# A change to a kernel

A Trainium2 kernel in raw Bass. Each change is traced through the code before it is run; then its result is given, and at the end why.

## The inputs

From the reference program:

~~~python
kernel_name = 'mk_gps_d1_gnn_r32_a1e355'
~~~

The reference program's inputs, by name, type and shape:

~~~text
x: float32 [3125, 256]
src: int32 [50000]
dst: int32 [50000]
edge_weight: float32 [50000]
L0_gnn_W: float32 [512, 256]
L0_gnn_b: float32 [256]
L0_mix_w_qkv: float32 [768, 256, 5]
L0_mix_bn_gamma: float32 [768]
L0_mix_bn_beta: float32 [768]
L0_mix_w_dw: float32 [768, 1, 5]
L0_mix_w_pw: float32 [768, 32, 1]
L0_mix_w_res: float32 [256, 512, 1]
L0_mix_b_res: float32 [256]
L0_ffn_Wr: float32 [256, 8]
L0_ffn_br: float32 [8]
L0_ffn_ln_g: float32 [8, 256]
L0_ffn_ln_b: float32 [8, 256]
L0_ffn_W1: float32 [8, 256, 1024]
L0_ffn_b1: float32 [8, 1024]
L0_ffn_W2: float32 [8, 1024, 256]
L0_ffn_b2: float32 [8, 256]
~~~

## The kernel

This version passes the check below. Parts that the changes do not touch are left out, as marked.

~~~python
from contextlib import ExitStack
import numpy as np
import concourse.bass as bass
from concourse import mybir
ALU = mybir.AluOpType
ACT = mybir.ActivationFunctionType
AX = mybir.AxisListType.X
F32 = mybir.dt.float32
BF16 = mybir.dt.bfloat16
F16 = mybir.dt.float16
I32 = mybir.dt.int32
I16 = mybir.dt.int16
ds = bass.ds
N, C, E = 3125, 256, 50000
T = 125
NT = N // T
EC = E // T
KC = 20
# ... lines 19 to 26 stand in the diff
assert NK * KC == EC and KG <= 128
GM = (EC * T + NT * (GE - 1)) // GE
EB = -(-GM // BG)
SB = -(-GM // EG)
EU = SB + NT - 1
EN = 2 * EU
UP = 228
RS = 8
RL = 3
BQ = 100
assert SB <= 2 * BQ and EU <= UP and UP % 12 == 0
SPARE = 2 * BQ * EG
MID = float(KG * GE // 2)
Q3 = 768
OC = Q3 // 128
NG = 16
TC = 500
NE, H = 8, 1024
TB = (2 * N + NE * 127) // 128
# ... lines 46 to 49 left out
WIDE = 6
# ... lines 51 to 53 left out
SR = 8
# ... lines 55 to 67 left out
MAXNORM = float(np.float32(1.0 - 1e-5))
REACH = float(np.arctanh(np.float64(MAXNORM)))
# ... lines 70 to 92 left out
def build(nc, io):
    with ExitStack() as ctx:
        def sb(name, shape, dt=F32):
            return ctx.enter_context(nc.sbuf_tensor(name, shape, dt))
        def sem(name):
            return ctx.enter_context(nc.semaphore(name))
        A = sb("arena_a", [128, OC * N])
        CC = sb("arena_c", [128, NT * C + 2 * N + GR * C])
        D = sb("arena_d", [128, 4 * H])
        ED = sb("arena_e", [128, 4 * H])
        X = sb("x", [128, NT, C])
# ... lines 104 to 109 left out
        def cutter(area):
            at = [0]
            def cut(n, dt=F32):
                a = area[:, at[0]:at[0] + n]
                at[0] += n
                return a if dt == F32 else a.bitcast(dt)
            return cut
        HC = A[:, :].rearrange("p (j n) -> p j n", j=OC)
# ... lines 118 to 120 left out
        S = CC[:, 0:2 * N]
        HT = S.rearrange("p (k n) -> p k n", k=2)
        R = CC[:, NT * C + 2 * N:]
        ring = R.rearrange("p (g c) -> p g c", g=GR)
        W2 = CC[:, 0:NE * 8 * C].rearrange("p (e k c) -> p e k c", e=NE, k=8)
        cut = cutter(small)
# ... lines 127 to 135 left out
        bcol = cut(2)
        b1T = cut(8 * NE).rearrange("p (j e) -> p j e", j=8)
        b1c = [cut(8) for _ in range(2)]
        ones3 = cut(64, BF16)
        (rstd, s1, nrm, sq_h, sq_s, cc_, epsc, o2, f2, tmpa, tmpb, tmpc, wgt1, wgt2, scl, hbias, rs1,
         root) = [cut(NT)[0:T, :] for _ in range(18)]
        stats = cut(NT * 6)[0:T, :].rearrange("p (t k) -> p t k", t=NT)
        mean_, var_ = [cut(NT)[0:T, :] for _ in range(2)]
        prod = A[0:T, 0:NT * EC // 2].bitcast(F16).rearrange("p (t c k) -> p t c k", t=NT, c=KC)
        cut = cutter(A[:, NT * EC // 2:])
        same = cut((KC - 1) * EC // 2, BF16)[0:T, :].rearrange("p (s n) -> p s n", s=KC - 1)
        tile_c = cut(EC // 2, BF16)[0:T, :]
        pc = cut(EC)[0:T, :]
        e_q = cut(EC // 2, BF16)[0:T, :]
        member = A[0:T, NT * EC:NT * EC + NT * EC // 2].bitcast(BF16).rearrange("p (t c k) -> p t c k", t=NT, c=KC)
        cut = cutter(A)
        hotq = [cut(NQ * KC // 2, BF16)[0:T, :].rearrange("p (a q c) -> p a q c", q=NQ, c=2) for _ in range(2)]
        hotf = [cut(NF * NQ * KC // 2, BF16)[0:T, :].rearrange("p (a n c) -> p a n c", n=NF * NQ, c=2) for _ in range(2)]
# ... lines 154 to 159 stand in the diff
        hb = [cut(C)[0:T, :] for _ in range(2)]
        ybuf = [cut(C)[0:T, :] for _ in range(2)] + [R[0:T, 2700 + C * s:2700 + C * s + C] for s in range(YB - 2)]
        cut = cutter(ED)
        field = cut(NF * EC // 2, BF16)[0:T, :].rearrange("p (f c) -> p f c", f=NF)
        iota_c = cut(128 * 4 // 2, BF16)[0:T, :].rearrange("p (n c) -> p n c", c=4)
        staged = cut(NK * GE * NF // 2)
        ebase = staged[0:T, 0:NT * NK // 2].bitcast(F16)
        stage = staged.bitcast(BF16).rearrange("p (k n) -> p k n", k=NK)
        didx = cut(NK, I32)
        keep_on = cut((NK - 1) * NT // 2 + 1, BF16)[:, 0:(NK - 1) * NT].rearrange("p (k t) -> p k t", t=NT)
        carry = [cut(GE * NF // 2, BF16)[0:NT, :] for _ in range(2)]
        gfirst_t = cut(NK)[0:NT, :]
        cut = cutter(ED[:, 3700:])
        trow, srow, nrow = [cut(n, I32) for n in (UP // 4, UP // 3, UP // 3)]
        cut = cutter(A[:, 11500:])
        iota_u, ubase, usb = [cut(UP) for _ in range(3)]
        ustep, ufrac, uneed = [cut(UP // 2, BF16)[0:NT, :] for _ in range(3)]
        usel = cut(UP, BF16).rearrange("p (q u) -> p q u", q=2)
        udiag = cut(3 * NT)[0:NT, :].rearrange("p (k t) -> p k t", k=3)
        ucol = cut(3)[0:NT, :]
        utile, uneed_f, upack = [cut(UP)[0:1, :] for _ in range(3)]
        place_hot = A[0:NT, 10000:10000 + NK * 64].bitcast(BF16).rearrange("p (k n) -> p k n", k=NK)
        cut = cutter(ED)
        recs_raw = cut(4 * 128 * NF // 2, BF16)[0:BQ, :].rearrange("p (q e f) -> p q e f", q=2, f=NF)
        wcols = cut(2 * UP)
# ... lines 185 to 190 stand in the diff
        cut = cutter(R)
        cut(2 * EC)
        gcmp = cut(NK * NT).rearrange("p (k t) -> p k t", k=NK)
        in_tile, in_chunk = [cut(NT * NK) for _ in range(2)]
        assert 2 * EC + 3 * NK * NT <= 2700
        cut = cutter(R[:, GR * C - 256:])
        ident_b, tri_b, ones_b = [cut(64, BF16) for _ in range(3)]
# ... lines 198 to 203 stand in the diff
        tot_b = cut(NT * NK // 2, BF16)[0:T, :]
        dest, over_, spare, keep = [cut(NK) for _ in range(4)]
        dumped = cut(NK)
        nblk, bcum = [cut(NT) for _ in range(2)]
        u3 = cut(3 * NT).rearrange("p (k t) -> p k t", k=3)
        ucum = cut(NT)
        cut = cutter(D)
        wq = cut(2 * Q3).rearrange("p (k c) -> p k c", k=2)
        bd = cut(OC * 128).rearrange("p (j c) -> p j c", j=OC)
        wres = cut(4 * C).rearrange("p (k c) -> p k c", k=4)
        bres = cut(C)[0:T, :]
        iota_g = D[:, 4096 - T * 4:4096].bitcast(BF16).rearrange("p (n c) -> p n c", c=8)
        cut = cutter(D)
        oT = [cut(500).rearrange("p (k n) -> p k n", k=4) for _ in range(2)]
        osq = cut(512)[0:T, :]
        cut = cutter(bn)
        dw, gamma, beta, bna, bnb, bnt = [cut(OC) for _ in range(6)]
        bst = cut(42 * OC).rearrange("p (j i k) -> p j i k", j=OC, i=7)
        bmv = cut(2 * OC).rearrange("p (j k) -> p j k", j=OC)
        cut = cutter(S)
# ... lines 224 to 228 left out
        cut = cutter(D)
        zT = [cut(2 * T).rearrange("p (k n) -> p k n", k=2) for _ in range(2)]
        cut = cutter(D)
# ... lines 232 to 237 left out
        cut = cutter(D)
        gel = [cut(H) for _ in range(2)]
        W1b = [a.rearrange("p (k h) -> p k h", k=2) for a in (D[:, 2 * H:4 * H], ED[:, 0:2 * H])]
        xsb = [ED[:, 2880 + ZW * s:2880 + ZW * s + ZW] for s in range(4)]
        cut = cutter(node)
        xeT = [cut(2 * 128).rearrange("p (k n) -> p k n", k=2) for _ in range(2)]
        ysb = [cut(C) for _ in range(2)]
        cut = cutter(ED)
# ... lines 246 to 257 left out
        cut = cutter(bn)
        fetch, home = [cut(TB, I32) for _ in range(2)]
# ... lines 260 to 264 left out
        expert_row = CC[:, NE * 8 * C:NE * 8 * C + TB].bitcast(I32)
        ps = ctx.enter_context(nc.psum_tensor("ps", [128, 8, 512], F32))
        psf = ps[:, :, :].rearrange("p b n -> p (b n)")
        def unit_sums(u):
            return ps[0:T, 6 + u % 2, 0:C]
        ld_src, ld_edges, ld_w, ld_bd = sem("ld_src"), sem("ld_edges"), sem("ld_w"), sem("ld_bd")
        ld_x = [sem(f"ld_x{u}") for u in range(5)]
        ld_g = sem("ld_g")
        zeroed, bd_zeroed = sem("zeroed"), sem("bd_zeroed")
        filled = sem("filled")
        pool_c = sem("pool_c")
        dve_step, pool_step = sem("dve_step"), sem("pool_step")
        row_in = sem("row_in")
        row_out = sem("row_out")
        act_go = sem("act_go")
        mix_added, m_gb = sem("mixing_added"), sem("m_gb")
        mixed = sem("mixed")
        ft_ready, f2_ready = sem("ft_ready"), sem("f2_ready")
        e_tile, e_mem, e_pairs, e_field = sem("edge_tiles"), sem("edge_members"), sem("edge_pairs"), sem("edge_fields")
# ... lines 284 to 289 stand in the diff
        e_dest, e_hot, e_mm, e_stage = sem("edge_dest"), sem("edge_hot"), sem("edge_sort_mm"), sem("edge_staged")
        e_scat, e_tr, e_rec = sem("edge_scattered"), sem("edge_transposed"), sem("edge_records")
        u_steps, u_mm, u_rows = sem("unit_steps"), sem("unit_mm"), sem("unit_rows")
        landed, freed = sem("superblocks_landed"), sem("superblocks_free")
        ln_ready, hb_ready = sem("ln_ready"), sem("hb_ready")
        tp_done, tp_evac = sem("tp_done"), sem("tp_evac")
        y_mm, y_ready, acc_ready, acc_init = sem("y_mm"), sem("y_ready"), sem("acc_ready"), sem("acc_init")
        y_out = [sem(f"y_stored{k}") for k in range(YB)]
        qk_mm, qk_act, qk_dve = sem("qk_mm"), sem("qk_act"), sem("qk_dve")
        bn_ready, hc_ready, bd_ready = sem("bn_ready"), sem("hc_ready"), sem("bd_ready")
        p_h, p_s, a_h, a_s, a_root = sem("mix_h"), sem("mix_s"), sem("mix_h_out"), sem("mix_s_out"), sem("mix_root")
        v_eps, a_den, v_at = sem("mix_eps"), sem("mix_den"), sem("mix_attention")
        p_tr, a_oT, a_sq, p_ft, a_out = sem("mix_tr"), sem("mix_oT"), sem("mix_sq"), sem("mix_ft"), sem("mix_out")
        recs_in = sem("recs_in")
        gix_ready = sem("gix_ready")
        gth = [sem(f"gathered{k}") for k in range(GR)]
        hot_ready, selm, g_mm, g_acc = sem("selection_hot"), sem("selection_ready"), sem("g_mm"), sem("g_acc")
        n_x, n_v, n_p = sem("node_rows"), sem("node_stats"), sem("node_rows_of_pool")
# ... lines 308 to 323 left out
        def _(sp):
# ... lines 325 to 333 left out
            sp.wait_ge(zeroed, 1 + SPARE // BQ // BG)
            sp.dma_start(io["rec_d"][0:SPARE, :].rearrange("(p j) f -> p (j f)", p=BQ), zero[0:BQ, :].bitcast(BF16)).then_inc(filled, 16)
# ... lines 336 to 354 left out
            sp.dma_start(recs_raw.rearrange("p q e f -> p q (e f)")[:, 0, :],
                         io["rec_d"][0:SPARE, :].rearrange("(q p g) n -> p q (g n)", q=2, p=BQ)[:, 0, :]).then_inc(recs_in, 16)
# ... lines 357 to 396 left out
            sp.dma_start(b2s, io["b2"].partition_broadcast(128)).then_inc(b_in, 16)
            out_t = io["out"][0:N, :].rearrange("(t p) c -> p t c", p=T)
            for u in range(5):
                t = 5 * u
                sp.dma_start(out_t[0:112, t:t + 5, :], X[0:112, t:t + 5, :]).then_inc(base_out, 16)
                sp.dma_start(out_t[112:T, t:t + 5, :], X[112:T, t:t + 5, :]).then_inc(base_out, 16)
        @block.gpsimd
        def _(pool):
            P = nc.gpsimd
            count = [0]
            def chain(ins):
                count[0] += 1
                ins.then_inc(pool_step, 1)
                pool.wait_ge(pool_step, count[0])
            P.iota(iota, [[1, 128]], base=0, channel_multiplier=0, allow_small_or_imprecise_dtypes=True).then_inc(pool_c, 1)
            P.iota(pcol, [[0, 1]], base=0, channel_multiplier=1, allow_small_or_imprecise_dtypes=True).then_inc(pool_c, 1)
            for mask, n in ((in_tile, NK), (in_chunk, NT)):
                m3 = mask.rearrange("p (a b) -> p a b", b=n)
# ... lines 415 to 424 stand in the diff
            P.iota(iota_c, [[1, 128], [0, 4]], base=0, channel_multiplier=0, allow_small_or_imprecise_dtypes=True).then_inc(pool_c, 1)
            P.iota(iota_g, [[1, T], [0, 8]], base=0, channel_multiplier=0, allow_small_or_imprecise_dtypes=True).then_inc(pool_c, 1)
            P.memset(zero, 0.0).then_inc(zeroed, 1)
            pool.wait_ge(zeroed, 1)
            empty = zero.bitcast(I16).rearrange("p (b g e f) -> p b (g e) f", g=BG, e=GE, f=NF)
            for b in range(SPARE // BQ // BG):
                P.iota(empty[:, b, :, 0], [[1, 128]], base=CODE + 512 * b, channel_multiplier=0, allow_small_or_imprecise_dtypes=True).then_inc(zeroed, 1)
            kt = "p (k t) -> p k t"
            gfirst_k, gcum_k, koff_k, delta_k = [a.rearrange(kt, k=NK) for a in (gfirst, gcum, koff, delta)]
            step_k = gcum2.rearrange("p (t k) -> p k t", t=NT)
            pool.wait_ge(e_groups, 1)
            pool.wait_ge(pool_c, 10)
            places = pcol.to_broadcast([128, NK])
            P.tensor_scalar(gcmp, gfirst_k, pcol, None, ALU.is_le)
            P.tensor_scalar(over_, gcum_k[:, :, NT - 1], pcol, None, ALU.is_le)
            chain(P.tensor_tensor(spare, spare, places, ALU.subtract))
            pool.wait_ge(e_part, 1)
            chain(P.tensor_tensor(over_[:, 0:NK - 1], over_[:, 0:NK - 1], dumped[:, 0:NK - 1], ALU.add))
            P.tensor_scalar(keep, over_, -1.0, 1.0, ALU.mult, ALU.add)
            chain(P.tensor_tensor(spare, spare, over_, ALU.mult))
            P.tensor_tensor(spare, spare, places, ALU.add)
            pool.wait_ge(e_small, 1)
            chain(P.tensor_tensor(delta_k, nblk.unsqueeze(1).to_broadcast([128, NK, NT]), step_k, ALU.subtract))
            P.tensor_copy(koff_k[:, :, 0:1], delta_k[:, :, 0:1])
            chain(P.tensor_tensor(koff_k[:, :, 1:NT], delta_k[:, :, 1:NT], delta_k[:, :, 0:NT - 1], ALU.subtract))
            chain(P.tensor_tensor(gcmp, gcmp, koff_k, ALU.mult))
            pool.sem_inc(e_offs, 1)
            P.iota(iota_u, [[1, UP]], base=0, channel_multiplier=0, allow_small_or_imprecise_dtypes=True).then_inc(pool_c, 1)
            for k in range(1, NK):
                P.tensor_scalar(place_hot[:, k, :], iota[0:NT, :], gfirst_t[:, k:k + 1], None, ALU.is_equal).then_inc(e_place, 1)
# ... lines 455 to 460 left out
            P.memset(bd, 0.0).then_inc(bd_zeroed, 1)
            for k in range(YB):
                pool.wait_ge(y_out[k], 16 * len(range(k, NT, YB)))
            pool.wait_ge(gix_ready, 1)
            for b in range(EB):
# ... lines 466 to 469 left out
                at = (2 * (b // 2 // BQ) + b % 2) * BQ + b // 2 % BQ
                pool.indirect_dma_start(ring[:, b % GR, :], None, io["y_d"],
                                        bass.IndirectOffsetOnAxis(gix[:, at:at + 1], 0)).then_inc(gth[b % GR], 16)
            pool.wait_ge(g_acc, EU)
            pool.wait_ge(mixed, 1)
            for t in range(2, NT, 3):
                chain(P.tensor_scalar(ACC[:, t, :], ACC[:, t, :], 0.0, None, ALU.max))
                P.tensor_tensor(X[0:T, t, :], ACC[:, t, :], X[0:T, t, :], ALU.add).then_inc(n_p, 1)
            lift = [T, NT, NE]
            pool.wait_ge(gate_w, 1)
            P.tensor_tensor(lg, oh1, wgt1.unsqueeze(2).to_broadcast(lift), ALU.mult)
            chain(P.tensor_tensor(cand, oh2, wgt2.unsqueeze(2).to_broadcast(lift), ALU.mult))
            P.tensor_tensor(gates[:, :, 0:NE], lg, cand, ALU.add).then_inc(g_ready, 1)
# ... lines 483 to 503 left out
        def _(pe):
            pe.wait_ge(e_mem, 1)
            for c in range(KC):
                mm = nc.tensor.matmul(ps[0:T, 0, 0:NT * NK], ident_b[0:T, 0:T], member[:, :, c, :], start=(c == 0), stop=(c == KC - 1))
            mm.then_inc(e_cnt, 1)
            pe.wait_ge(e_pairs, 1)
            for d in range(1, KC):
                lo = NK * d if d > 1 else 0
                nc.tensor.matmul(ps[0:T, 3, lo:EC], ident_b[0:T, 0:T], same[:, d - 1, lo:EC], start=(d == 1), stop=False)
# ... lines 513 to 516 left out
            def turn(t):
                pe.wait_ge(hb_ready, t + 1)
                need(pe, tp_evac, t - 1)
                for k in range(2):
                    mm = nc.tensor.transpose(ps[:, 4 - 2 * (t % 2), 128 * k:128 * k + T],
                                             hb[t % 2][:, 128 * k:128 * k + 128], ident[0:T, 0:T])
                mm.then_inc(tp_done, 1)
            def nodes(t):
# ... lines 525 to 527 left out
                for k in range(2):
                    mm = nc.tensor.matmul(ps[0:T, 5 + t % 3, :], HT[:, k, T * t:T * t + T], gnn2[:, k, :], start=(k == 0), stop=(k == 1))
                mm.then_inc(y_mm, 1)
# ... lines 531 to 537 left out
            for u in range(5):
                pe.wait_ge(e_prod, u + 1)
                for t in range(5 * u, 5 * u + 5):
                    mm = nc.tensor.matmul(ps[0:T, 3, 0:EC], ident_h[0:T, 0:T], prod[:, t, :, :].rearrange("p c k -> p (c k)"),
                                          start=False, stop=(t == NT - 1))
            mm.then_inc(e_slot, 1)
            for t in range(EARLY, AHEAD):
                tile(t)
            for k in range(NK):
                pe.wait_ge(e_hot, k + 1)
                need(pe, e_stage, k - 1)
                for c in range(KC):
                    mm = nc.tensor.matmul(ps[:, k % 2, 0:NF * NQ], hotp[k % 2][:, c // 4, :, c % 4], hotf[k % 2][:, c // 2, :, c % 2],
                                          start=(c == 0), stop=(k == 0 and c == KC - 1))
                    if k >= 1 and c == KC // 2:
# ... lines 553 to 556 left out
                        nc.tensor.matmul(ps[0:NT, 3, 0:NF * NQ], keep_on[:, k - 1, :], stage[:, k - 1, :], start=True, stop=True).then_inc(e_left, 1)
                if k >= 1:
                    pe.wait_ge(e_place, k)
                    pe.wait_ge(e_carry, k)
                    mm = nc.tensor.matmul(ps[:, k % 2, 0:NF * NQ], place_hot[:, k, :],
                                          carry[(k - 1) % 2], start=False, stop=True)
                mm.then_inc(e_mm, 1)
                for t in range(tiles_to(k), tiles_to(k + 1)):
                    tile(t)
            pe.wait_ge(u_steps, 1)
            pe.wait_ge(e_carry, NK - 1)
            pe.wait_ge(tp_evac, NT)
            nc.tensor.matmul(ps[:, 3, 0:UP], ones_b[0:NT, :], ustep, start=True, stop=True)
            nc.tensor.matmul(ps[:, 3, UP:2 * UP], ones_b[0:NT, :], ufrac, start=True, stop=True)
            nc.tensor.matmul(ps[:, 4, 0:UP], ones_b[0:NT, :], uneed, start=True, stop=True).then_inc(u_mm, 1)
            pe.wait_ge(e_stage, NK)
            pe.wait_ge(recs_in, 32)
            psb = psf[:, 0:256].bitcast(BF16)
            for q in range(2):
                for j in range(2):
                    at = 128 * (2 * q + j)
                    mm = nc.tensor.transpose(psb[:, at:at + BQ], recs_raw[:, q, 128 * j:128 * j + 128, 0], ident_b[0:BQ, 0:BQ])
            mm.then_inc(e_tr, 1)
# ... lines 580 to 589 stand in the diff
            blocks = {}
            def sum_edges(u):
                if u % 3 == 0:
                    packed = pe.value_load(srow[0:1, u // 3:u // 3 + 1], min_val=0, max_val=2 ** 24 - 1)
                    for i in range(3):
                        blocks[u + i] = pe.compute_val((packed >> 8 * i) & 255)
                s = blocks.pop(u)
                at = nc.s_assert_within(pe.compute_val((s & (RS - 1)) * 2), 0, GR - 2,
                                        skip_runtime_bounds_check_because="three bits, doubled")
                pe.wait_ge(landed, pe.compute_val(s + 1))
                pe.wait_ge(selm, 2 * u + 2)
                need(pe, g_acc, u - 1)
                for j in range(2):
                    mm = nc.tensor.matmul(unit_sums(u), sel[(2 * u + j) % SR], ring[:, ds(at + j, 1), :].rearrange("p a c -> p (a c)"),
                                          start=(j == 0), stop=(j == 1))
                mm.then_inc(g_mm, 1)
            pe.wait_ge(ld_w, 16 * 11)
            def project(n):
# ... lines 608 to 610 left out
                for k in range(2):
                    mm = nc.tensor.matmul(ps[:, j, 0:w], wq[:, k, 128 * j:128 * j + 128], HT[:, k, i * TC:i * TC + w],
                                          start=(k == 0), stop=(k == 1))
                mm.then_inc(qk_mm, 1)
# ... lines 615 to 619 left out
            def channel_rows(t):
# ... lines 621 to 623 left out
                for j in range(OC):
                    mm = nc.tensor.transpose(psf[0:T, 128 * j:128 * j + 128], HC[:, j, T * t:T * t + T], ident)
                mm.then_inc(p_h, 1)
            def channel_sums(t):
                pe.wait_ge(bd_ready, 1)
                need(pe, a_s, t)
                for j in range(OC):
                    mm = nc.tensor.matmul(psf[0:T, 1024 + 128 * j:1152 + 128 * j], HC[:, j, T * t:T * t + T], bd[:, j, :],
                                          start=True, stop=True)
                mm.then_inc(p_s, 1)
            def mix_transpose(t):
                pe.wait_ge(v_at, 5 * (t + 1))
                need(pe, a_oT, t)
                for k in range(4):
                    mm = nc.tensor.transpose(ps[:, 4, 128 * k:128 * k + T], o[t % 2][:, 128 * k:128 * k + 128], ident[0:T, 0:T])
                mm.then_inc(p_tr, 1)
            def mix_out(t):
                pe.wait_ge(a_oT, t + 1)
                need(pe, a_out, t)
                for k in range(4):
                    mm = nc.tensor.matmul(ps[0:T, 5, 0:C], oT[t % 2][:, k, :], wres[:, k, :],
                                          start=(k == 0), stop=(k == 3))
                mm.then_inc(p_ft, 1)
# ... lines 647 to 668 left out
            def logits(t):
                pe.wait_ge(z_T, t + 1)
                for k in range(2):
                    mm = nc.tensor.matmul(ps[0:T, 7, NE * t:NE * (t + WIDE)], zT[t % 2][:, k, :],
                                          Wr[:, k, :].unsqueeze(1).to_broadcast([128, WIDE, NE]), start=(k == 0), stop=(k == 1))
                mm.then_inc(z_lg, 1)
            def token_transposes(t):
# ... lines 676 to 680 left out
                for k in range(2):
                    mm = nc.tensor.transpose(ps[:, t % 2, 128 * k:128 * k + T], X[0:T, t, 128 * k:128 * k + 128], ident[0:T, 0:T])
                mm.then_inc(z_tr, 1)
# ... lines 684 to 693 left out
            for g in range(len(LA) - 1):
# ... lines 695 to 697 left out
                for i in range(4 * LA[g], min(4 * LA[g + 1], 2 * NT)):
                    a = i // 4 - LA[g]
                    mm = nc.tensor.matmul(ps[:, 2, 0:2 * TB], lists[g % 2][:, a, :, i % 4],
                                          owner[g % 2][:, a, 1:3, :, i % 4].rearrange("p f b -> p (f b)"),
                                          start=(i == 0), stop=(i == 2 * NT - 1))
                mm.then_inc(l_mm, 1)
            pe.wait_ge(w1_in, 16 * NE)
            pe.wait_ge(tok_slots, 1)
            def ex_x(b, s, r):
                need(pe, m_xn, b + 1)
                need(pe, m_xe, 2 * b)
                for k in range(2):
                    mm = nc.tensor.transpose(ps[:, 6, 128 * k:128 * k + 128], xsb[s][:, 128 * k:128 * k + 128], ident)
                mm.then_inc(m_xt, 1)
            def ex_1(b, s):
# ... lines 713 to 715 left out
                for j in range(8):
                    for k in range(2):
                        mm = nc.tensor.matmul(psf[:, 1024 * s + 128 * j:1024 * s + 128 * j + 128],
                                              W1b[s][:, k, 128 * j:128 * j + 128], xeT[s][:, k, :],
                                              start=(k == 0), stop=(k == 1))
                mm.then_inc(m_g1, 1)
            def ex_2(b, s, e):
# ... lines 723 to 725 left out
                for k in range(8):
                    mm = nc.tensor.matmul(out, gel[s][:, 128 * k:128 * k + 128], W2[:, ds(e, 1), k, :], start=(k == 0), stop=(k == 7))
                mm.then_inc(m_g2, 1)
# ... lines 729 to 742 left out
        def _(act):
            act.dma_start(src_i, io["src"].rearrange("(p c) -> p c", p=T)).then_inc(ld_src, 16)
            act.dma_start(dst_i, io["dst"].rearrange("(p c) -> p c", p=T)).then_inc(ld_edges, 16)
            act.dma_start(w_e, io["edge_weight"].rearrange("(p c) -> p c", p=T)).then_inc(ld_edges, 16)
# ... lines 747 to 775 left out
            def stage_out(k):
                act.wait_ge(e_mm, k + 1)
                nc.scalar.activation(stage[:, k, :].rearrange("p (e f) -> p f e", f=NF),
                                     ps[:, k % 2, 0:NF * NQ].rearrange("p (f q) -> p f q", f=NF), ACT.Copy).then_inc(e_stage, 1)
# ... lines 780 to 784 left out
            def carry_out(k):
                act.wait_ge(e_left, k + 1)
                nc.scalar.activation(carry[k % 2].rearrange("p (f e) -> p f e", f=NF),
                                     ps[0:NT, 3, 0:NF * NQ].rearrange("p (e f) -> p f e", f=NF), ACT.Copy).then_inc(e_carry, 1)
# ... lines 789 to 795 left out
            act.dma_start(recs_raw.rearrange("p q e f -> p q (e f)")[:, 1, :],
                          io["rec_d"][0:SPARE, :].rearrange("(q p g) n -> p q (g n)", q=2, p=BQ)[:, 1, :]).then_inc(recs_in, 16)
            act.wait_ge(gix_ready, 1)
            act.wait_ge(e_rec, 3)
            def select(b):
# ... lines 801 to 804 left out
                nc.scalar.activation(sel[b % SR], hot[b // 8 % 2][:, :, b % 8], ACT.Copy, scale=wcols[:, b:b + 1]).then_inc(selm, 1)
# ... lines 806 to 825 left out
            def rows_out(t):
                act.wait_ge(p_h, t + 1)
                need(act, v_at, 5 * (t - 1))
                h = psf[0:T, 0:Q3]
# ... lines 830 to 832 left out
            def sums_out(t):
                act.wait_ge(p_s, t + 1)
                s2 = psf[0:T, 1024:1024 + Q3]
# ... lines 836 to 912 left out
            def gelu(b, s, r):
# ... lines 914 to 916 left out
                for j in range(8):
                    ins = nc.scalar.activation(gel[s % 2][:, 128 * j:128 * j + 128],
                                               psf[:, 1024 * (s % 2) + 128 * j:1024 * (s % 2) + 128 * j + 128], ACT.Gelu,
# ... lines 920 to 931 left out
        def _(v):
            V = nc.vector
            count = [0]
            def chain(ins):
                count[0] += 1
                ins.then_inc(dve_step, 1)
                v.wait_ge(dve_step, count[0])
            V.memset(ones, 1.0)
            V.memset(ones3, 1.0)
            V.memset(ones_b, 1.0)
            v.wait_ge(pool_c, 2)
            V.tensor_scalar(tri_b, iota, pcol, None, ALU.is_gt)
            V.tensor_scalar(ident_b, iota, pcol, None, ALU.is_equal)
            V.tensor_scalar(ident_h, iota, pcol, None, ALU.is_equal)
            V.tensor_scalar(ident, iota, pcol, None, ALU.is_equal)
            v.wait_ge(ld_src, 16)
            chain(V.tensor_copy(src_f, src_i))
            chain(V.tensor_scalar(e1, src_f, 1.0 / T, down(T), ALU.mult, ALU.add))
            chain(V.tensor_scalar(tile_f, e1, ROUND, -ROUND, ALU.add, ALU.add))
            chain(V.tensor_copy(tile_c.rearrange("p (c k) -> p k c", c=KC), tile_f.rearrange("p (k c) -> p k c", k=NK)))
            for t in range(NT):
                hit = V.tensor_scalar(member[:, t, :, :].rearrange("p c k -> p (c k)"), tile_c, float(t), None, ALU.is_equal)
            hit.then_inc(e_mem, 1)
            V.memset(same[:, 0, 0:NK], 0.0)
# ... lines 956 to 964 stand in the diff
                    st = V.bn_stats(stats[:, t, :], X[0:T, t, :])
            chain(st)
            def layer_aggr():
                chain(V.tensor_tensor(tmpa, stats[:, :, 2], stats[:, :, 5], ALU.add))
                V.tensor_tensor(mean_, stats[:, :, 1], stats[:, :, 4], ALU.add)
                chain(V.tensor_tensor(tmpb, stats[:, :, 1], stats[:, :, 4], ALU.subtract))
                chain(V.scalar_tensor_tensor(tmpb, tmpb, 0.25, tmpb, ALU.mult, ALU.mult))
                chain(V.tensor_scalar(mean_, mean_, 0.5, None, ALU.mult))
                chain(V.scalar_tensor_tensor(var_, tmpa, 1.0 / C, tmpb, ALU.mult, ALU.add))
            layer_aggr()
            chain(V.tensor_scalar(tmpa, var_, LN_EPS, None, ALU.add))
            v.sem_inc(row_in, 1)
            tk = "p (t k) -> p t k"
            kt = "p (k t) -> p k t"
            v.wait_ge(e_cnt, 1)
            V.tensor_copy(tot_b, ps[0:T, 0, 0:NT * NK]).then_inc(e_totb, 1)
            v.wait_ge(row_out, 1)
            chain(V.reciprocal(rstd, nrm))
            chain(V.tensor_tensor(tmpa, var_, rstd, ALU.mult))
            V.scalar_tensor_tensor(tmpa, tmpa, float(C), rstd, ALU.mult, ALU.mult).then_inc(row_in, 1)
# ... lines 985 to 987 left out
            chain(V.tensor_tensor(delta, gcum2, ps[:, 2, 0:NT * NK], ALU.subtract))
# ... lines 989 to 1003 left out
            chain(V.tensor_tensor(sq_s, sq_s, s1, ALU.subtract))
# ... lines 1005 to 1015 left out
            chain(V.tensor_tensor(koff.rearrange("p (k t) -> p t k", k=NK), ng.rearrange(tk, t=NT), below.rearrange(tk, t=NT), ALU.subtract))
            chain(V.tensor_tensor_scan(gcum, in_chunk, koff, 0.0, ALU.mult, ALU.add))
            chain(V.tensor_tensor(gfirst, gcum, koff, ALU.subtract))
            chain(V.tensor_tensor(gcum2.rearrange(tk, t=NT), gfirst.rearrange("p (k t) -> p t k", k=NK), below.rearrange(tk, t=NT), ALU.subtract))
            chain(V.scalar_tensor_tensor(koff[0:T, :], gcum2[0:T, :], float(GE), before_[0:T, :], ALU.mult, ALU.add))
            chain(V.scalar_tensor_tensor(ebase, ps[0:T, 1, 0:NT * NK], -MID, koff[0:T, :], ALU.add, ALU.add))
            v.sem_inc(e_groups, 1)
            for u in range(5):
                V.tensor_tensor(prod[:, 5 * u:5 * u + 5, :, :], member[:, 5 * u:5 * u + 5, :, :],
                                ebase.rearrange(tk, t=NT)[:, 5 * u:5 * u + 5, :].unsqueeze(2).to_broadcast([T, 5, KC, NK]),
# ... lines 1026 to 1029 left out
            chain(V.tensor_tensor(nblk, bcum, nblk, ALU.subtract))
            v.sem_inc(e_small, 1)
            chain(V.tensor_tensor(ng_t[:, :, 0:NK - 1], ng_t[:, :, 0:NK - 1], below_t[:, :, 1:NK], ALU.subtract))
# ... lines 1033 to 1037 left out
            chain(V.tensor_tensor(own, gfirst_k[0:NT, :, :], ident[0:NT, 0:NT].unsqueeze(1).to_broadcast([NT, NK, NT]), ALU.mult))
            chain(V.tensor_reduce(gfirst_t, own, AX, ALU.add))
            v.sem_inc(e_part, 1)
            def slots(lo, hi):
                cols = slice(KC * lo, KC * hi)
                chain(V.tensor_scalar(pa.rearrange("p (k c) -> p k c", k=NK)[:, lo:hi, :],
                                      ps[0:T, 3, 0:EC].rearrange("p (c k) -> p k c", c=KC)[:, lo:hi, :], MID, None, ALU.add))
                chain(V.tensor_scalar(pb[:, cols], pa[:, cols], 1.0 / GE, down(GE), ALU.mult, ALU.add))
                chain(V.tensor_scalar(e_p[:, cols], pb[:, cols], ROUND, -ROUND, ALU.add, ALU.add))
                chain(V.scalar_tensor_tensor(e_q[:, cols], e_p[:, cols], -float(GE), pa[:, cols], ALU.mult, ALU.add))
            def unit_steps():
                first, odd, whole = [u3[:, i, :] for i in range(3)]
                chain(V.tensor_scalar(whole, bcum, 1.0 / EG, down(EG), ALU.mult, ALU.add))
                chain(V.tensor_scalar(whole, whole, ROUND, -ROUND, ALU.add, ALU.add))
                chain(V.scalar_tensor_tensor(odd, whole, float(EG), bcum, ALU.mult, ALU.is_lt))
                chain(V.tensor_tensor_scan(ucum, odd, odd, 0.0, ALU.add, ALU.max))
                chain(V.tensor_tensor(first, whole, ucum, ALU.add))
                chain(V.tensor_tensor(udiag, u3[0:NT, :, :], ident[0:NT, 0:NT].unsqueeze(1).to_broadcast([NT, 3, NT]), ALU.mult))
                chain(V.tensor_reduce(ucol, udiag, AX, ALU.add))
                v.wait_ge(pool_c, 11)
                V.tensor_scalar(ustep, iota_u[0:NT, :], ucol[:, 0:1], None, ALU.is_ge)
                V.tensor_scalar(ufrac, iota_u[0:NT, :], ucol[:, 0:1], ucol[:, 1:2], ALU.is_ge, ALU.mult)
                chain(V.tensor_scalar(uneed, iota_u[0:NT, :], ucol[:, 2:3], ucol[:, 1:2], ALU.is_ge, ALU.mult))
# ... lines 1061 to 1067 stand in the diff
                chain(V.tensor_scalar(usb, usb, SB - 1.0, None, ALU.min))
                V.tensor_scalar(usel[:, 0, :], usb, pcol, None, ALU.is_equal)
                V.tensor_scalar(usel[:, 1, :], usb, pcol2, None, ALU.is_equal)
                by3 = [a[0:1, :].rearrange("p (a d) -> p a d", d=3) for a in (usb, uneed_f)]
                for a, out in zip(by3, (srow, nrow)):
                    pk = upack[:, 0:UP // 3]
                    chain(V.scalar_tensor_tensor(pk, a[:, :, 2], 256.0, a[:, :, 1], ALU.mult, ALU.add))
                    chain(V.scalar_tensor_tensor(out[0:1, :], pk, 256.0, a[:, :, 0], ALU.mult, ALU.add))
                by4 = utile.rearrange("p (a d) -> p a d", d=4)
                pk = upack[:, 0:UP // 4]
                chain(V.scalar_tensor_tensor(pk, by4[:, :, 3], 32.0, by4[:, :, 2], ALU.mult, ALU.add))
                chain(V.scalar_tensor_tensor(pk, pk, 32.0, by4[:, :, 1], ALU.mult, ALU.add))
# ... lines 1080 to 1086 stand in the diff
                cols = slice(KC * k, KC * k + KC)
                h = k % 2
                need(v, e_mm, k - 1)
                V.tensor_tensor(hotp[h], e_p[:, cols].rearrange("p (a c) -> p a c", c=4).unsqueeze(2).to_broadcast([T, KC // 4, 128, 4]),
                                iota_c.unsqueeze(1).to_broadcast([T, KC // 4, 128, 4]), ALU.is_equal)
                two = [T, KC // 2, NQ, 2]
                chain(V.tensor_tensor(hotq[h], e_q[:, cols].rearrange("p (a c) -> p a c", c=2).unsqueeze(2).to_broadcast(two),
                                      iota_c[:, 0:NQ, 0:2].unsqueeze(1).to_broadcast(two), ALU.is_equal))
                for f in range(NF):
                    last = V.tensor_tensor(hotf[h][:, :, NQ * f:NQ * f + NQ, :], hotq[h],
                                           field[:, f, cols].rearrange("p (a c) -> p a c", c=2).unsqueeze(2).to_broadcast(two), ALU.mult)
                last.then_inc(e_hot, 1)
                if k == 1:
                    slots(2, NK)
                    v.sem_inc(e_read, 1)
                    v.wait_ge(e_offs, 1)
                    chain(V.tensor_reduce(dest, gcmp, AX, ALU.add))
                    chain(V.tensor_tensor(dest, dest, keep, ALU.mult))
                    V.tensor_tensor(didx, dest, spare, ALU.add).then_inc(e_dest, 1)
                if k == 2:
                    unit_steps()
            unit_rows()
            v.wait_ge(ld_g, 48)
            v.wait_ge(acc_ready, NT)
            v.wait_ge(e_scat, 16 * NK)
            HB = NT // 2
            def bias(lo, hi):
                V.tensor_tensor(ACC[:, lo:hi, :], ACC[:, lo:hi, :], bg[0:T, :].unsqueeze(1).to_broadcast([T, hi - lo, C]),
                                ALU.add).then_inc(acc_init, 1)
# ... lines 1116 to 1132 stand in the diff
                if 8 * n >= EN:
                    return
                need(v, selm, min(8 * (n - 1), EN))
                V.tensor_tensor(hot[n % 2], rowb[:, 8 * n:8 * n + 8].unsqueeze(1).to_broadcast([128, T, 8]), iota_g,
                                ALU.is_equal).then_inc(hot_ready, 1)
            hots(0)
            hots(1)
            bias(HB, NT)
            v.wait_ge(acc_init, 2)
            rows = {}
            def digits(u):
                if u % 4 or u >= EU:
                    return
                packed = v.value_load(trow[0:1, u // 4:u // 4 + 1], min_val=0, max_val=32 ** 4 - 1)
                for i in range(min(4, EU - u)):
                    rows[u + i] = v.compute_val((packed >> 5 * i) & 31)
            def add_sums(u):
                if u == 0:
# ... lines 1151 to 1186 left out
            V.tensor_tensor(bnb, beta, bnb, ALU.subtract).then_inc(bn_ready, 1)
# ... lines 1188 to 1207 left out
            def products(t):
# ... lines 1209 to 1211 left out
                V.tensor_tensor(grouped(o[t % 2]), grouped(rden), ksum.unsqueeze(2).to_broadcast([T, NG, 32]), ALU.mult).then_inc(v_at, 1)
# ... lines 1213 to 1289 left out
            V.tensor_copy(iota_4, iota[0:T, :].unsqueeze(2).to_broadcast([T, 128, 4]))
# ... lines 1291 to 1295 left out
            V.tensor_copy(tile_b[:, 0:2 * NT].rearrange("p (t c) -> p t c", c=2), iota[0:T, 0:NT].unsqueeze(2).to_broadcast([T, NT, 2]))
            V.tensor_scalar(emin, iota[0:T, 0:NE], -100.0, None, ALU.add)
            V.tensor_scalar(pone, pcol, 1.0, None, ALU.add)
            chain(V.tensor_scalar(ppad, pcol, float(N + 1), None, ALU.add))
# ... lines 1300 to 1307 left out
            chain(V.tensor_tensor(part, mean_.unsqueeze(2).to_broadcast(lift),
                                  ps[0:T, 3, 0:NE].unsqueeze(1).to_broadcast(lift), ALU.mult))
            chain(V.tensor_tensor(part, part, rstd.unsqueeze(2).to_broadcast(lift), ALU.mult))
            chain(V.tensor_tensor(part, br[0:T, :].unsqueeze(1).to_broadcast(lift), part, ALU.subtract))
            v.wait_ge(z_lg, NT)
            chain(V.tensor_tensor(lg, ps[0:T, 7, 0:NT * NE].rearrange("p (t e) -> p t e", t=NT), rstd.unsqueeze(2).to_broadcast(lift), ALU.mult))
            chain(V.tensor_tensor(lg, lg, part, ALU.add))
            eidx = iota[0:T, 0:NE].unsqueeze(1).to_broadcast(lift)
            eneg = emin.unsqueeze(1).to_broadcast(lift)
            def best(values, m, idx, hot):
                chain(V.tensor_reduce(m, values, AX, ALU.max))
                chain(V.tensor_tensor(t1, values, m.unsqueeze(2).to_broadcast(lift), ALU.is_equal))
                chain(V.scalar_tensor_tensor(t1, t1, -100.0, eidx, ALU.mult, ALU.add))
                chain(V.tensor_reduce(idx, t1, AX, ALU.min))
                chain(V.tensor_tensor(hot, eneg, idx.unsqueeze(2).to_broadcast(lift), ALU.is_equal))
# ... lines 1323 to 1326 left out
            V.tensor_tensor(e21, m2, m1, ALU.subtract).then_inc(row_in, 1)
# ... lines 1328 to 1338 left out
            V.tensor_tensor(pos, cs, ps[0:T, 0, 0:200], ALU.subtract)
            chain(V.tensor_tensor(adj8, bend, bexp, ALU.subtract))
            chain(V.scalar_tensor_tensor(cand, adj8.unsqueeze(1).to_broadcast(lift), 128.0, pos.rearrange("p (e t) -> p t e", e=NE),
# ... lines 1342 to 1349 left out
            def columns(a, g):
                n = LA[g + 1] - LA[g]
                return a[:, 4 * LA[g]:4 * LA[g + 1]].rearrange("p (a c) -> p a c", c=4).unsqueeze(2), n
            def slot_lists(g):
                need(v, l_mm, g - 1)
                sp_, n = columns(slot_p, g)
                V.tensor_tensor(lists[g % 2][:, 0:n, :, :], sp_.to_broadcast([T, n, 128, 4]),
                                iota_4.unsqueeze(1).to_broadcast([T, n, 128, 4]), ALU.is_equal)
                sq_, n = columns(slot_q, g)
                V.tensor_tensor(owner[g % 2][:, 0:n, 0, :, :], sq_.to_broadcast([T, n, TB, 4]),
                                iota_4[:, 0:TB, :].unsqueeze(1).to_broadcast([T, n, TB, 4]), ALU.is_equal).then_inc(l_hot, 1)
            def slot_tiles(g):
                v.wait_ge(l_hot, g + 1)
                tb_, n = columns(tile_b, g)
                V.tensor_tensor(owner[g % 2][:, 0:n, 2, :, :], owner[g % 2][:, 0:n, 0, :, :], tb_.to_broadcast([T, n, TB, 4]),
# ... lines 1365 to 1370 left out
            def block_experts():
                chain(V.tensor_tensor(bcmp, iota[0:1, 0:TB].unsqueeze(2).to_broadcast([1, TB, NE]),
                                      bend[0:1, :].unsqueeze(1).to_broadcast([1, TB, NE]), ALU.is_ge))
# ... lines 1374 to 1385 left out
            chain(V.scalar_tensor_tensor(lcol, ps[:, 2, TB:2 * TB], float(T), ocol, ALU.mult, ALU.add))
# ... lines 1387 to 1435 left out
def kernel(x, src, dst, edge_weight, L0_gnn_W, L0_gnn_b, L0_mix_w_qkv, L0_mix_bn_gamma, L0_mix_bn_beta,
# ... lines 1437 to 1455 left out
    io["rec_d"] = nc.dram_tensor("rec_d", (SPARE + NK * 128, GE * NF), BF16, kind="Internal").ap()
# ... lines 1457 to 1459 left out
~~~

## The check

Each version is built for the chip and then run in the instruction-level simulator with its race detector on. The run must end, and the outputs must be finite and agree with the reference within bounds. A version can fail by a data race, a semaphore race, a deadlock, NaN or inf, wrong values, a read of memory that it has not written, or a refusal by the build. The simulator fills memory that was never written with NaN and refuses most reads of bytes that still belong to an earlier tile.

## Change 1, to the kernel above

~~~diff
--- before.py
+++ after.py
@@ -19,8 +19,11 @@
 NK = EC // KC
 GE = 32
 NQ = GE
-NF = 5
-CODE = 0x3000
+NF = 4
+CODE = 0x1000
+ROW = 0xFFF
+TOP = 0x3000
+LOW = 0x3FFF
 EG = 8
 BG = 128 // GE
 KG = (KC * T + 2 * NT * (GE - 1)) // GE
@@ -154,6 +157,7 @@
         cut = cutter(A[:, 15000:])
         src_i, dst_i = [cut(EC, I32)[0:T, :] for _ in range(2)]
         w_e, src_f, tile_f, e1 = [cut(EC)[0:T, :] for _ in range(4)]
+        w_bits = w_e.bitcast(I32)
         zero = S[:, 3750:3750 + SPARE // BQ * GE * NF // 2]
         cut = cutter(A[:, 15000:])
         hotp = [cut(64 * KC, BF16)[0:T, :].rearrange("p (a n c) -> p a n c", n=128, c=4) for _ in range(2)]
@@ -185,6 +189,9 @@
         gix = cut(4 * BQ, I32)
         rowb = cut(UP, BF16)
         cut = cutter(ED)
+        code = [cut(2 * UP, I32) for _ in range(2)]
+        code += [a[:, 0:2 * UP].bitcast(I32) for a in (ED[:, 2108:2656], ED[:, 2656:3656])]
+        cut = cutter(ED)
         hot = [cut(T * 4, BF16).rearrange("p (n c) -> p n c", c=8) for _ in range(2)]
         cut = cutter(ED[:, 2656:])
         sel = [cut(T) for _ in range(SR)]
@@ -198,6 +205,9 @@
         ident_h = cut(64, F16)
         cut = cutter(R)
         pa, pb = [cut(EC)[0:T, :] for _ in range(2)]
+        cut = cutter(R)
+        bits = [cut(EC, I32)[0:T, :] for _ in range(3)] + [w_bits]
+        codes = [field[:, f, :].bitcast(I16) for f in range(NF)]
         e_p = bn[0:T, 40:40 + EC // 2].bitcast(BF16)
         cut = cutter(D)
         ng, gcum, gcum2, gfirst, koff, delta = [cut(NT * NK) for _ in range(6)]
@@ -284,6 +294,7 @@
         e_part, e_read, e_place = sem("edge_partial_groups"), sem("edge_places_read"), sem("edge_first_places")
         e_left, e_carry = sem("edge_groups_left"), sem("edge_groups_carried")
         e_offs = sem("edge_offsets")
+        e_bits = sem("edge_weight_bits")
         e_cnt, e_totb, e_pre = sem("edge_counts"), sem("edge_counts_copied"), sem("edge_prefixes")
         e_groups, e_small = sem("edge_groups"), sem("edge_tile_totals")
         e_prod, e_slot = sem("edge_products"), sem("edge_slots_summed")
@@ -415,10 +426,9 @@
                 P.memset(m3[:, :, 0:1], 0.0).then_inc(pool_c, 1)
                 P.memset(m3[:, :, 1:n], 1.0).then_inc(pool_c, 1)
             pool.wait_ge(ld_edges, 32)
-            chain(P.tensor_copy(field[:, 2, :], w_e))
-            chain(P.tensor_tensor(w_e, w_e, field[:, 2, :], ALU.subtract))
-            chain(P.tensor_copy(field[:, 3, :], w_e))
-            P.tensor_tensor(field[:, 4, :], w_e, field[:, 3, :], ALU.subtract).then_inc(e_field, 1)
+            pool.wait_ge(e_bits, 1)
+            P.tensor_scalar(codes[2], bits[2], float(CODE), None, ALU.add)
+            P.tensor_scalar(codes[3], bits[3], float(CODE), None, ALU.add).then_inc(e_field, 1)
             P.iota(pcol2, [[0, 1]], base=BQ, channel_multiplier=1, allow_small_or_imprecise_dtypes=True).then_inc(pool_c, 1)
             P.iota(spare, [[128, NK]], base=SPARE, channel_multiplier=1,
                    allow_small_or_imprecise_dtypes=True).then_inc(pool_c, 1)
@@ -580,10 +590,10 @@
             pe.wait_ge(u_rows, 1)
             pe.wait_ge(y_ready, NT)
             pe.wait_ge(acc_ready, NT)
-            for f in range(1, NF):
+            for f in range(NF):
                 for j in range(2):
                     for q in range(2):
-                        mm = nc.tensor.matmul(ps[:, (1, 2, 5, 6)[f - 1], UP * j:UP * j + UP], recs_raw[:, q, 128 * j:128 * j + 128, f],
+                        mm = nc.tensor.matmul(ps[:, (1, 2, 5, 6)[f], UP * j:UP * j + UP], recs_raw[:, q, 128 * j:128 * j + 128, f],
                                               usel[0:BQ, q, :], start=(q == 0), stop=(q == 1))
             mm.then_inc(e_tr, 1)
             pe.wait_ge(e_rec, 3)
@@ -956,9 +966,6 @@
             for d in range(1, KC):
                 pair_ = V.tensor_tensor(same[:, d - 1, NK * d:EC], tile_c[:, NK * d:EC], tile_c[:, 0:EC - NK * d], ALU.is_equal)
             pair_.then_inc(e_pairs, 1)
-            V.tensor_scalar(field[:, 1, :].bitcast(I16), src_i, float(CODE), None, ALU.add).then_inc(e_field, 1)
-            v.wait_ge(ld_edges, 32)
-            V.tensor_scalar(field[:, 0, :].bitcast(I16), dst_i, float(CODE), None, ALU.add).then_inc(e_field, 1)
             for u in range(5):
                 v.wait_ge(ld_x[u], 32)
                 for t in range(5 * u, 5 * u + 5):
@@ -1061,7 +1068,7 @@
                 v.sem_inc(u_steps, 1)
             def unit_rows():
                 v.wait_ge(u_mm, 1)
-                V.tensor_scalar(ubase, ps[:, 3, 0:UP], float(T), float(CODE), ALU.mult, ALU.add)
+                V.tensor_scalar(ubase, ps[:, 3, 0:UP], float(T), None, ALU.mult)
                 V.tensor_scalar(utile, ps[0:1, 3, 0:UP], NT - 1.0, None, ALU.min)
                 V.tensor_tensor(uneed_f, iota_u[0:1, :], ps[0:1, 4, 0:UP], ALU.add)
                 chain(V.tensor_tensor(usb, iota_u, ps[:, 3, UP:2 * UP], ALU.subtract))
@@ -1080,7 +1087,13 @@
                 chain(V.scalar_tensor_tensor(trow[0:1, :], pk, 32.0, by4[:, :, 0], ALU.mult, ALU.add))
                 v.sem_inc(u_rows, 1)
             v.wait_ge(e_slot, 1)
-            v.wait_ge(e_field, 3)
+            v.wait_ge(ld_edges, 32)
+            V.tensor_scalar(bits[0], w_bits, 16, TOP, ALU.logical_shift_right, ALU.bitwise_and)
+            V.tensor_scalar(bits[1], w_bits, 18, TOP, ALU.logical_shift_right, ALU.bitwise_and)
+            chain(V.tensor_scalar(bits[2], w_bits, LOW, None, ALU.bitwise_and))
+            V.tensor_scalar(bits[3], w_bits, 14, LOW, ALU.logical_shift_right, ALU.bitwise_and).then_inc(e_bits, 1)
+            V.scalar_tensor_tensor(codes[0], bits[0], float(CODE), dst_i, ALU.add, ALU.add).then_inc(e_field, 1)
+            V.scalar_tensor_tensor(codes[1], bits[1], float(CODE), src_i, ALU.add, ALU.add).then_inc(e_field, 1)
             v.wait_ge(pool_c, 10)
             slots(0, 2)
             for k in range(NK):
@@ -1116,17 +1129,26 @@
             bias(0, HB)
             v.wait_ge(e_tr, 1)
             gix4 = gix.rearrange("p (q n) -> p q n", q=4)
-            V.tensor_scalar(gix4, psf[:, 0:256].bitcast(I16).rearrange("p (q n) -> p q n", q=4)[:, :, 0:BQ], -float(CODE), 0.0,
-                            ALU.add, ALU.max).then_inc(gix_ready, 1)
+            chain(V.tensor_scalar(gix4, psf[:, 0:256].bitcast(I16).rearrange("p (q n) -> p q n", q=4)[:, :, 0:BQ], -float(CODE), 0.0,
+                                  ALU.add, ALU.max))
+            V.tensor_scalar(gix, gix, ROW, None, ALU.bitwise_and).then_inc(gix_ready, 1)
             v.wait_ge(e_tr, 2)
             by_unit = "p (u j) -> p j u"
-            w2_, row2 = wcols.rearrange(by_unit, j=2), rowb.rearrange(by_unit, j=2)
-            row_codes = ps[:, 1, 0:2 * UP].bitcast(I16).rearrange("p (j u h) -> p j u h", j=2, h=2)[:, :, :, 1]
-            parts = [ps[:, k, 0:2 * UP].rearrange("p (j u) -> p j u", j=2) for k in (2, 5, 6)]
-            V.tensor_tensor(row2, row_codes, ubase.unsqueeze(1).to_broadcast([128, 2, UP]), ALU.subtract)
-            chain(V.tensor_copy(w2_, parts[0]))
-            chain(V.tensor_tensor(w2_, w2_, parts[1], ALU.add))
-            chain(V.tensor_tensor(w2_, w2_, parts[2], ALU.add))
+            w2_, row2 = wcols.bitcast(I32).rearrange(by_unit, j=2), rowb.rearrange(by_unit, j=2)
+            both = [a.rearrange("p (j u) -> p j u", j=2) for a in code]
+            def unpack(f):
+                raw = ps[:, (1, 2, 5, 6)[f], 0:2 * UP].bitcast(I16).rearrange("p (n h) -> p n h", h=2)[:, :, 1]
+                return V.tensor_scalar(code[f], raw, -float(CODE), 0.0, ALU.add, ALU.max)
+            for f in (1, 0, 2):
+                unpack(f)
+            chain(unpack(3))
+            V.scalar_tensor_tensor(code[3], code[3], 14, code[2], ALU.logical_shift_left, ALU.bitwise_or)
+            V.tensor_scalar(code[0], code[0], 12, 28, ALU.logical_shift_right, ALU.logical_shift_left)
+            chain(V.tensor_scalar(code[2], code[1], 12, 30, ALU.logical_shift_right, ALU.logical_shift_left))
+            V.tensor_tensor(code[0], code[0], code[2], ALU.bitwise_or)
+            chain(V.tensor_scalar(code[1], code[1], ROW, None, ALU.bitwise_and))
+            V.tensor_tensor(row2, both[1], ubase.unsqueeze(1).to_broadcast([128, 2, UP]), ALU.subtract)
+            chain(V.tensor_tensor(w2_, both[3], both[0], ALU.bitwise_or))
             v.wait_ge(gix_ready, 1)
             v.sem_inc(e_rec, 3)
             def hots(n):
~~~

### Trace

1. Hunks in diff order.
- Constants: NF 5→4, CODE 0x3000→0x1000, new ROW, TOP, LOW; sizes of field, hotf, staged, carry, recs_raw, zero, rec_d shrink.
- `w_bits`: I32 view of `w_e`.
- `code[0..3]`: I32 views in ED at 0:456, 456:912, 2108:2564, 2656:3112.
- `bits[0..2]`: I32 cuts of R at 0:400, 400:800, 800:1200; `bits[3]` is `w_bits`; `codes[f]` are I16 views of `field`.
- New semaphore `e_bits`.
- Pool: three-way weight split replaced by a wait on `e_bits` and two adds; this stands ahead of the remaining iotas.
- PE: unit matmuls now cover f = 0..3 into banks 1, 2, 5, 6.
- DVE: early field writes and their `ld_edges` wait removed.
- DVE: `ubase` loses CODE.
- DVE: `wait_ge(e_field, 3)` replaced by six bit instructions that increment `e_bits` and `e_field`.
- DVE: `gix` masked by ROW; rows and weights decoded through `code`.

2. Constants. EC = 400, NK = 20, BG = 4, SPARE = 2·100·8 = 1600. GM = (50000 + 775)//32 = 1586, SB = 199, EU = 223. `zero` is 16·32·4/2 = 1024 words, down from 1280. The PSUM width NF·NQ is 128. All cuts shrink, so space is not in question.

3. Can `e_bits` arrive, given where Pool now waits? Pool's `wait_ge(e_bits, 1)` precedes the iotas that raise `pool_c` from 6 to 10, the `zero` memset and the `e_groups` wait. Count of `pool_c` before the wait: two iotas plus two memsets for each of two masks = 6. DVE increments `e_bits` after `v.wait_ge(e_slot, 1)`. Printed DVE waits before that point: `pool_c` 2, `ld_src`, `ld_x`, `e_cnt`, `row_out`, `e_slot`, `ld_edges`. `pool_c ≥ 10` comes after the increment. `e_slot` follows PE's waits on `e_mem`, `e_pairs`, `e_prod`, all DVE increments. No printed wait on that path needs a Pool instruction behind `e_bits`. Parts of lines 985–1037, and lines 531–537 and 747–775, are left out, so a cycle there cannot be shown. On the printed lines no cycle forms.

4. Do `bits` collide with live data in R? `cut(2 * EC)` puts `gcmp` at R 800:1300 (NK·NT = 500), so `bits[2]` (800:1200) lies on `gcmp`; `bits[0]`, `bits[1]` lie on `pa`, `pb`.
- `pa`, `pb`: first written in `slots(0, 2)` by DVE, after `v.wait_ge(pool_c, 10)`. The reads of `bits[0]` and `bits[1]` by the two `scalar_tensor_tensor` carry only `e_field` increments. `pool_c` reaches 10 without waiting on those two reads. The overwrite is thus a same-engine write after read in DVE's queue, which the Trainium skill (PSUM — Partial Sum Buffer) calls strict FIFO; that fixes issue order only. A possible report, not a certain one.
- `gcmp`: written by Pool's `P.tensor_scalar(gcmp, gfirst_k, ...)` after `pool.wait_ge(pool_c, 10)`. Those increments come from Pool instructions issued after the read of `bits[2]`. DVE's write of `bits[2]` precedes it through `e_bits`. The pair is ordered only as far as later Pool completions cover the earlier read.

5. In-place `bits[3]`. It overwrites `w_bits`, which the three earlier instructions read. `chain(...)` on `bits[2]` waits for the third to complete before the overwrite. `codes[0]` reads `bits[0]` after that same chain. Pool reads `bits[2]`, `bits[3]` after `e_bits`, which rides on the `bits[3]` instruction. This part closes on the chain and on `e_bits`.

6. Which waits went with the removed lines? `v.wait_ge(ld_edges, 32)` is reinstated before the bit instructions. `v.wait_ge(e_field, 3)` is deleted, and the hunk adds no other wait on `e_field`. The increments remain: one from Pool, two from DVE, total 3. The hunk's printed context runs from `v.wait_ge(e_slot, 1)` through `for k in range(NK):`, and the loop body follows at `cols = slice(...)`, so this stretch is complete.

7. Who reads `field`, and what orders it? For k = 0: `need(v, e_mm, -1)`, then `hotp`, `chain(hotq)`, then `V.tensor_tensor(hotf[h][...], hotq[h], field[:, f, cols]..., ALU.mult)` for f = 0..3.
- f = 0, 1: written by DVE; the four chains in `slots(0, 2)` stand between write and read. Covered.
- f = 2, 3: written by Pool. The only DVE wait tied to Pool between `e_bits` and this read is `pool_c ≥ 10`. Values 7 to 10 come from the iotas of `pcol2`, `spare`, `iota_c`, `iota_g`, issued after the two adds, with no Pool wait on the adds' completion in between.
The Trainium skill (GPSIMD Engine Reference) states that each Q7 core starts an instruction as soon as it finishes its share of the one before, and that an instruction completes only when all eight cores are done, with writes landed. It also warns that consecutive Pool instructions form no barrier. All four iotas are issued to all cores. Completion of the tenth increment therefore means every core has passed its share of the two adds. The passing code also uses this shape: `gcmp` has no increment of its own, and DVE reads it after `e_offs`, but that follows chains. Here `pool_c ≥ 10` is a completion increment of a later instruction on the writing engine, and it orders the read.

8. Does `hotp` overwrite sources still being read? `hotp[0]` is at A 15000:16280, over `src_i`, `dst_i`, `w_e` (15800:16200). Pool reads `bits[3]` there. DVE's write of `hotp[0]` follows `pool_c ≥ 10`, the same edge as step 7. DVE's own reads of `src_i`, `dst_i` precede the chains in `slots`.

9. Values. `codes[0]` = bits 28–29 of w at positions 12–13, plus 0x1000 plus dst (≤ 3124 < 4096). The range 0x1000..0x4FFF gives positive normal bf16 patterns, carried exactly by one-hot products. `codes[2]` = low 14 bits + CODE, `codes[3]` = bits 14–27 + CODE; same range. Decode: `code[3] << 14 | code[2]` gives bits 0–27; `code[0] >> 12 << 28` and `code[1] >> 12 << 30` restore the top four bits. All fp32 adds stay below 2^24. Empty slots give 0 − CODE clamped to 0, so weight 0.

10. Field roles. `codes[0]` holds `dst_i` as field 0 did, feeding `gix`; `codes[1]` holds `src_i`, feeding `row2` through `code[1] & ROW` minus `ubase` = T·tile. The filler iota gives CODE + 512b + n ≤ CODE + 1663, unchanged by the mask. Consistent.

11. Overlaps in the decode. recs_raw is now 1024 words, `wcols` 1024:1480; `gix` and `rowb` would end at 1994 if cut next (lines left out). `code[0..1]` overlay recs_raw, last read by PE before `e_tr` = 2, which DVE awaits. `code[2]` is overwritten after being read by the neighbouring-but-one instruction, a same-engine write after read without a wait. The read-after-write pairs each have a chain between. `hot` and `sel` overwrite `code` only after the final chain.

12. Legality. The new operands include I32 shifts and masks with immediates on DVE, and an I32→I16 add on Pool in SBUF. The immediate `14` in a bitwise `scalar_tensor_tensor` is new; the Trainium skill does not say whether it is refused.

13. Weighing. No fault is certain on the printed lines. Possible ones, in order met: a refusal of a bitwise operand form, a cycle through the omitted lines caused by Pool's new early wait, and a race report on the dropped `e_field` wait or the same-engine overwrites. The riskiest new access is DVE's read of `field[:, 2:4]` and its write of `hotp[0]`, closed by `v.wait_ge(pool_c, 10)`. The forecast is a pass, with moderate confidence.

Verdict before the run: it passes the check (chance of passing: 57 in 100).

### Result

The version failed with a data race.

~~~text
RaceCondition: Single-core race (core 0)
WRITE(arena_c) without proper synchronization with prior op READ(arena_c) which is DVE instruction #142, but this WRITE is only synchronized with DVE instructions through #141.
Prior Instruction I-18650 : DVE TensorScalarPtr out=[dt.int16@arena_e_set:[[8192, 125], [1, 400]]] in=[dt.int32@arena_c_set+12650:[[16746, 125], [1, 400]], 4096, dt.int32@arena_a_set+15400:[[18750, 125], [1, 400]]] op0=AluOpType.add reverse0=False op1=AluOpType.add reverse1=False apply_transpose=False is_tensor_scalar_addr=False is_scalar_tensor_tensor=True is_tensor_tensor_scan=False negate_second_output=False  update:S[edge_fields]++1
Current Instruction I-18653 : DVE TensorScalarPtr wait:S[pool_c]>=10 out=[dt.float32@arena_c_set+12650:[[16746, 125], [1, 40]]] in=[dt.float32@ps_set+1536:[[4096, 125], [1, 2], [20, 20]], 2016] op0=AluOpType.add reverse0=False op1=AluOpType.bypass reverse1=False apply_transpose=False is_tensor_scalar_addr=False is_scalar_tensor_tensor=False is_tensor_tensor_scan=False negate_second_output=False  update:S[dve_step]++1
~~~

## Trying a fix

Step 4 found it: DVE read #142 of `bits[0]` meets the `pa` write at +12650, covered only through #141. Restoring `v.wait_ge(e_field, 3)` counts both DVE adds and Pool's last. Step 11's `code[2]` overwrite is the same slip; a `chain` mends it.

~~~diff
--- before.py
+++ after.py
@@ -1095,4 +1095,5 @@
             V.scalar_tensor_tensor(codes[0], bits[0], float(CODE), dst_i, ALU.add, ALU.add).then_inc(e_field, 1)
             V.scalar_tensor_tensor(codes[1], bits[1], float(CODE), src_i, ALU.add, ALU.add).then_inc(e_field, 1)
+            v.wait_ge(e_field, 3)
             v.wait_ge(pool_c, 10)
             slots(0, 2)
@@ -1143,5 +1144,5 @@
                 unpack(f)
             chain(unpack(3))
-            V.scalar_tensor_tensor(code[3], code[3], 14, code[2], ALU.logical_shift_left, ALU.bitwise_or)
+            chain(V.scalar_tensor_tensor(code[3], code[3], 14, code[2], ALU.logical_shift_left, ALU.bitwise_or))
             V.tensor_scalar(code[0], code[0], 12, 28, ALU.logical_shift_right, ALU.logical_shift_left)
             chain(V.tensor_scalar(code[2], code[1], 12, 30, ALU.logical_shift_right, ALU.logical_shift_left))
~~~

The restored wait needs all three increments, so `pa`, `pb` and `hotp[0]` are written after the last reads of `bits`. Pool's add needs only `e_bits`, already raised, so no deadlock follows. The chain finishes the read of `code[2]` before its overwrite and shifts `dve_step` counts consistently. What remains is a fault beyond the first report: live data under `code` through omitted lines, or a wrong value from the shifts. A pass is likely. Chance of passing: 82 in 100.

The patched version passed the check.

The run confirms the build and the results of both edits together; it does not show that the `chain` was needed, and nothing ran on a chip. The restored wait cures the fault, since the bit views stay and their reads now complete first. Pool's adds need more than `e_bits`: they also stand behind `pool.wait_ge(ld_edges, 32)`. DVE has waited for that count by then, so the argument against a deadlock holds.

## Why change 1 failed

The rule comes from the message: a DVE write over bytes that an earlier DVE instruction reads needs a semaphore wait or an explicit drain covering that read; queue order does not count. Before the change no `bits` view lay on `pa`, and `v.wait_ge(e_field, 3)` stood between the field writes and `slots(0, 2)`.

The Trainium skill (VectorE: DVE Perf Modes) measures stale same-engine reads after writes; for a write after a read, harm on a chip is unsettled here (not run).

The trace in hindsight. Step 4 found the pair and released it: "A possible report, not a certain one." It had already stated that `pool_c` reaches 10 without waiting on those reads, so the order was missing on every schedule. Step 6 noted the deleted `e_field` wait, but steps 7 and 8 tested it only against `field` and `hotp`, and step 13 ranked the wrong access as riskiest. Its "No fault is certain on the printed lines." was false, since the printed lines show the missing order.

Of `pa` and `pb`, only `pa` is exposed; `pb` is written after the first chain in `slots`.

Step 11 miscounted: `cut(UP, BF16)` takes 228 words, so `rowb` ends at 2108, not 1994, and the lines that it calls left out stand in the diff. Step 2's "All cuts shrink" passes over the new cuts `bits` and `code`; `bits[0]` is the one that lies on `pa`. Step 7 was also wrong that the passing code leaves `gcmp` without an increment: its last write is `chain(P.tensor_tensor(gcmp, gcmp, koff_k, ALU.mult))`.

The patched version also waits before the overwrite of `code[2]`, so whether that pair alone is reported was not run. Nor was step 7's reliance on `pool_c` alone, since the patched version waits on `e_field` as well.

To carry over. When a change lays a new scratch view over an existing buffer, find the next write to those bytes and name the semaphore wait or explicit drain that covers the last read, even when both are on DVE. If no wait or explicit drain before that write by an engine instruction covers the read, forecast a race report; a deleted wait on the reader's increment is a reason to look, and another wait may still cover the read, as the first chain in `slots` does for `pb`.
